# A change to a kernel

A Trainium2 kernel in raw Bass. Each change is traced through the code before it is run; then its result is given, and at the end why.

## The inputs

From the reference program:

~~~python
kernel_name = 'mk_xattn_ffn_d1_seqx_r8_b8fdf1'
~~~

The reference program's inputs, by name, type and shape:

~~~text
x: float32 [64, 64, 128]
ctx_1024: float32 [64, 64, 128]
L0_xattn_Wq: float32 [128, 128]
L0_xattn_bq: float32 [128]
L0_xattn_Wkv: float32 [256, 128]
L0_xattn_bkv: float32 [256]
L0_xattn_q_gamma: float32 [8]
L0_xattn_k_gamma: float32 [8]
L0_ffn_w1: float32 [128, 512]
L0_ffn_b1: float32 [512]
L0_ffn_w2: float32 [512, 128]
L0_ffn_b2: float32 [128]
~~~

## The kernel

This version passes the check below. Parts that the changes do not touch are left out, as marked.

~~~python
from contextlib import ExitStack
import numpy as np
import concourse.bass as bass
from concourse import mybir
F32 = mybir.dt.float32
F16 = mybir.dt.float16
I32 = mybir.dt.int32
ALU = mybir.AluOpType
ACT = mybir.ActivationFunctionType
AX = mybir.AxisListType
P = 128
BATCH, SEQ, DIM = 64, 64, 128
TOKENS = BATCH * SEQ
HEADS, DH = 16, 8
FF = 512
TILES = TOKENS // P
STEPS = TILES // 2
PAIRS = HEADS // 2
ROWS = 32
KT = HEADS * ROWS // P
SIDE = 2 * HEADS * ROWS
K_BASE = SIDE + ROWS
VW = 16
VB = 5
GT = 4
GROUPS = TILES // GT
GTOK = GT * P
CH = FF // P
UNITS = 2
UW = CH // UNITS * GTOK
SAFE_SCORE = 60.0
LOWEST_SHIFT = -60000.0
LN_EPS = 1e-5
RMS_EPS = 1.1920928955078125e-07
FIX = 256.0
ROUND = 12582912.0
SEG = 64
def xattn_ffn(nc, x_d, ctx_d, wq_d, bq_d, wkv_d, bkv_d, gq_d, gk_d, w1_d, b1_d, w2_d, b2_d, out_d):
    x_tok = x_d.rearrange("b n d -> (b n) d").rearrange("(t p) d -> p t d", p=P)
    c_tok = ctx_d.rearrange("b n d -> (b n) d").rearrange("(t p) d -> p t d", p=P)
    out_tok = out_d.rearrange("b n d -> (b n) d").rearrange("(t p) d -> p t d", p=P)
    wkv_v = wkv_d.rearrange("(c p) i -> p c i", p=P)
    w2_v = w2_d.rearrange("(c p) d -> p c d", p=P)
    def runs(n, count):
        return not isinstance(n, int) or 0 <= n < count
    ctx = ExitStack()
    with ctx:
        def sb(name, shape, dt=F32):
            return ctx.enter_context(nc.sbuf_tensor(name, shape, dt))
        def ps(name, shape, dt=F32):
            return ctx.enter_context(nc.psum_tensor(name, shape, dt))
        ident = sb("ident", [P, P])
        ident16 = sb("ident16", [P, P], F16)
        pick16 = sb("pick16", [P, P], F16)
        minus_half = sb("minus_half", [P, 4])
        rms_eps = sb("rms_eps", [P, 1])
        round_c = sb("round_c", [P, 1])
        round_out = sb("round_out", [P, 1])
        gelu_lo = sb("gelu_lo", [P, 1])
        gelu_hi = sb("gelu_hi", [P, 1])
        wq_raw = sb("wq_raw", [P, DIM])
        wq_c = sb("wq_c", [P, DIM])
        wkv_raw = sb("wkv_raw", [P, 2, DIM])
        wqT = sb("wqT", [P, DIM])
        wqgT = sb("wqgT", [P, DIM])
        wkT = sb("wkT", [P, HEADS, DH])
        wvT = sb("wvT", [P, 2, 4, 2, DH])
        bkv_rep = sb("bkv_rep", [P, 2 * DIM])
        bv_rep = sb("bv_rep", [P, 4, 2, DH])
        gq_rep = sb("gq_rep", [P, DH])
        gk_rep = sb("gk_rep", [P, DH])
        gqk = sb("gqk", [P, DH])
        w1 = sb("w1", [P, FF])
        w1_last = sb("w1_last", [P, FF])
        w2 = sb("w2", [P, CH, DIM])
        B_K, B_2, B_END = 0, DIM, 2 * DIM
        BR = 96
        b_rows = sb("b_rows", [BR, B_END])
        b_rest = sb("b_rest", [BR, B_END])
        b_parts = sb("b_parts", [P, B_END], F16)
        one_row = sb("one_row", [1, P])
        x_all = sb("x_all", [P, TOKENS])
        c_in = [sb(f"c_in{k}", [P, 2, DIM]) for k in range(2)]
        stats = [sb(f"stats{k}", [P, 4, 3]) for k in range(2)]
        stats_guard = sb("stats_guard", [P, 6])
        moments = sb("moments", [P, 1, 2])
        var_eps = sb("var_eps", [P, 4])
        rstd = [sb(f"rstd{k}", [P, 4]) for k in range(2)]
        xn2_all = sb("xn2_all", [P, TOKENS])
        xn = sb("xn", [P, 2, DIM])
        xcT = sb("xcT", [P, 2, 2, P])
        qk_sq = sb("qk_sq", [P, 2, 2, DIM])
        ms = sb("ms", [P, 4 * HEADS])
        ms_ln = sb("ms_ln", [P, 4 * HEADS])
        rms_inv = sb("rms_inv", [P, 4 * HEADS])
        qk_hat = sb("qk_hat", [P, 2, 2, DIM])
        parts = [sb(f"parts{k}", [P, 2 * K_BASE + 32], F16) for k in range(2)]
        def side(buf, which):
            return parts[buf][:, K_BASE * which:K_BASE * which + SIDE]
        def slot(buf, which, n):
            return side(buf, which).rearrange("p (g s d) -> p g s d", s=4, d=DH)[:, :, n, :]
        def both(buf, offset, stride):
            return parts[buf][:, offset:offset + 2 * stride].rearrange("p (w r) -> p w r", w=2)[:, :, 0:SIDE].rearrange(
                "p w (g s d) -> p w g s d", s=4, d=DH)
        high_slots = [both(buf, 0, K_BASE + DH)[:, :, :, 0:2, :] for buf in range(2)]
        low_slot = [both(buf, 2 * DH, K_BASE - 2 * DH)[:, :, :, 0, :] for buf in range(2)]
        partsT = [sb(f"partsT{buf}", [P, 2, 2, KT, P], F16) for buf in range(2)]
        probs = [[sb(f"probs{buf}{i}", [P, 2, 2, P]) for i in range(4)] for buf in range(2)]
        v_blank = sb("v_blank", [P, 2 * VW])
        v_blk = [sb(f"v_blk{k}", [P, 4, PAIRS, 2, VW]) for k in range(VB)]
        outT = sb("outT", [P, 2, 2, P])
        den_inv = sb("den_inv", [P, 2 * HEADS])
        attn = sb("attn", [P, 2 * DIM])
        gqk_sq = sb("gqk_sq", [P, DH])
        bound_sq = sb("bound_sq", [P, 1])
        minus_max = sb("minus_max", [P, TILES * HEADS], F16)
        row_max = sb("row_max", [P, 4, KT])
        x_guard = sb("x_guard", [P, DIM])
        c_guard = sb("c_guard", [P, DIM])
        xn_guard = sb("xn_guard", [P, 1, DIM])
        x2T = [sb(f"x2T{k}", [P, GTOK]) for k in range(2)]
        hz = [sb(f"hz{u}", [P, UW]) for u in range(UNITS)]
        seg0 = [sb(f"seg0{u}", [P, UW]) for u in range(UNITS)]
        frac = [sb(f"frac{u}", [P, UW], I32) for u in range(UNITS)]
        g_lo = [sb(f"g_lo{k}", [P, UW]) for k in range(3)]
        y_raw = [sb(f"y_raw{u}", [P, UW]) for u in range(UNITS)]
        act_q = [sb(f"act_q{u}", [P, UW // GTOK, GTOK]) for u in range(UNITS)]
        banks_p = ps("banks_p", [P, 2048])
# ... lines 129 to 136 left out
        def bank_s(i):
            return banks_s[i // 2][:, 512 * (i % 2):512 * (i % 2 + 1)]
        names = """wq_loaded wkv_loaded bq_loaded gammas_loaded bkv_loaded b2_loaded ffw_loaded b1_loaded identity_set identity_ready consts_set consts_ready
            pick_set one_set b_zeroed v_template v_cleared v_ones v_blanked parts_zeroed parts_cleared wq_centred wq_transposed wkv_transposed wq_ready wqg_ready w_ready setup_dve
            gqk_ready bk_ready b_ready ffn_ready
            x_loaded c_loaded c_free ln_stats ln_var ln_rstd xn_ready
            in_t in_t_copied qk_proj qk_squared ms_ready ms_logged rms_ready qk_normed
            hi_ready shift_ready lo_ready parts_t0 parts_t1 scores_ready probs_ready v_proj v_evac
            pv_done outT_copied out_back den_ready attn_ready x1_ready
            bound_sq_ready g_done g_loaded g_stats g_moments g_var g_rstd g_xn g_in_t g_in_copied
            g_qk g_squared g_ms g_logged g_rms g_normed  g_high g_parts_t g_parts_copied g_scores g_max
            ln2_stats xn2_ready x2_t x2_t_copied hz_first h_proj hz_ready
            seg_ready frac_ready glo_ready ghi_ready rise_ready slope_done gelu0_done gelu1_done actq0_ready actq1_ready
            actq0_used ff_proj ffr_ready y_ready y_stored tail_sum tail_act tail_proj tail_rounded tail_ready""".split()
        S = {n: ctx.enter_context(nc.semaphore(n)) for n in names}
        def wait(eng, name, value):
            if not isinstance(value, int) or value > 0:
                eng.wait_ge(S[name], value)
        def wait_alone(eng, name, value):
            wait(eng, name, value)
            if not isinstance(value, int):
                eng.nop(nofuse=True)
        block = ctx.enter_context(nc.Block())
        SAFE_BITS = int(np.float32((SAFE_SCORE / DH) ** 2).view(np.int32))
        def guarded(eng, tile_stages, before=None):
            eng.wait_ge(S["bound_sq_ready"], 1)
            bits = eng.value_load(bound_sq[0:1, 0:1].bitcast(I32))
            with eng.If(bits > SAFE_BITS):
                if before is not None:
                    before()
                with eng.Fori(0, TILES) as t:
                    tile_stages(t)
                eng.wait_ge(S["g_done"], TILES + 1)
        def tok(step_or_group, tile, tiles_per):
            return bass.ds((step_or_group * tiles_per + tile) * P, P)
        @block.sync
        def _(sp):
            def load_x(s):
                wait(sp, "x_loaded", s * 16)
                sp.dma_start(x_all[:, bass.ds(s * 2 * P, 2 * P)].rearrange("p (t d) -> p t d", t=2),
                             x_tok[:, bass.ds(s * 2, 2), :]).then_inc(S["x_loaded"], 16)
            def load_c(s, par):
                wait(sp, "c_loaded", s * 16)
                wait(sp, "c_free", s * 16 if not isinstance(s, int) or s > 1 else 0)
                sp.dma_start(c_in[par][:], c_tok[:, bass.ds(s * 2, 2), :]).then_inc(S["c_loaded"], 16)
            load_x(0)
            load_c(0, 0)
            for dst, src in ((gq_rep[:], gq_d), (gk_rep[:], gk_d)):
                sp.dma_start(dst, src.unsqueeze(0).to_broadcast([P, DH])).then_inc(S["gammas_loaded"], 16)
            sp.dma_start(bkv_rep[:], bkv_d.unsqueeze(0).to_broadcast([P, 2 * DIM])).then_inc(S["bkv_loaded"], 16)
            load_x(1)
            load_c(1, 1)
            sp.dma_start(b_rows[:, B_2:B_END], b2_d.unsqueeze(0).to_broadcast([BR, DIM])).then_inc(S["b2_loaded"], 16)
            load_x(2)
            load_x(3)
            def guard(t):
                sp.wait_ge(S["g_done"], t + 1)
                sp.dma_start(x_guard[:], x_tok[:, t, :]).then_inc(S["g_loaded"], 16)
                sp.dma_start(c_guard[:], c_tok[:, t, :]).then_inc(S["g_loaded"], 16)
            def turn_parts(s):
                sp.wait_ge(S["hi_ready"], s + 1)
                sp.wait_ge(S["shift_ready"], s + 1)
                sp.wait_ge(S["lo_ready"], s + 1)
                wait(sp, "scores_ready", 4 * (s - 1))
                for which in range(2):
                    sp.dma_start_transpose(partsT[s % 2][:, which, :, :, :].rearrange("p t k n -> p (t k) n"),
                                           side(s % 2, which)).then_inc(S[f"parts_t{s % 2}"], 16)
            guarded(sp, guard)
            load_c(2, 0)
            for s in range(STEPS):
# ... lines 207 to 212 left out
                if s == 4:
                    sp.dma_start(w1_last[:], w1_d[DIM - 1:DIM, :].to_broadcast([P, FF])).then_inc(S["ffw_loaded"], 16)
                if s == 5:
                    sp.dma_start(w2[:], w2_v).then_inc(S["ffw_loaded"], 16)
                if s == 9:
                    sp.wait_ge(S["ffn_ready"], 1)
                    sp.dma_start(w1[DIM - 1:DIM, :], b1_d.unsqueeze(0)).then_inc(S["b1_loaded"], 16)
                turn_parts(s)
            for g in range(0, GROUPS - 1):
                sp.wait_ge(S["y_ready"], g + 1)
                sp.dma_start(out_tok[:, bass.ds(g * GT, GT), :],
                             x_all[:, bass.ds(g * GTOK, GTOK)].rearrange("p (t d) -> p t d", t=GT)).then_inc(S["y_stored"], 16)
            t0 = TILES - GT
            sp.wait_ge(S["tail_ready"], 1)
            sp.dma_start(out_tok[:, t0:t0 + 2, :], x_all[:, P * t0:P * (t0 + 2)].rearrange("p (t d) -> p t d", t=2)).then_inc(S["y_stored"], 16)
            sp.wait_ge(S["tail_ready"], 2)
            sp.dma_start(out_tok[:, t0 + 2:t0 + 4, :], x_all[:, P * (t0 + 2):P * (t0 + 4)].rearrange("p (t d) -> p t d", t=2)).then_inc(S["y_stored"], 16)
            sp.wait_ge(S["y_stored"], 16 * (GROUPS + 1))
        @block.gpsimd
        def _(pool):
            g = nc.gpsimd
            g.memset(ident[:], 0.0).then_inc(S["identity_set"], 1)
            pool.wait_ge(S["identity_set"], 1)
            g.affine_select(out=ident[:], in_=ident[:], compare_op=ALU.not_equal, fill=1.0, base=0,
                            pattern=[[-1, P]], channel_multiplier=1).then_inc(S["identity_ready"], 1)
            g.memset(minus_half[:], -0.5).then_inc(S["consts_set"], 1)
            pool.wait_ge(S["consts_set"], 1)
            for k in range(2):
                g.memset(v_blk[k][:], 0.0).then_inc(S["v_cleared"], 1)
            pool.wait_ge(S["v_cleared"], 2)
            pool.wait_ge(S["v_template"], 3)
            for k in range(2):
                g.tensor_copy(v_blk[k][:].rearrange("p b q h e -> p (b q) h e")[:, :, :, DH],
                              v_blank[:].rearrange("p (h e) -> p h e", e=VW)[:, :, DH].unsqueeze(1).to_broadcast([P, 4 * PAIRS, 2])).then_inc(S["v_ones"], 1)
            def unit(out, x, mean, by, done):
                g.tensor_scalar(out[:, 0:DIM - 1], x[:, 0:DIM - 1], mean, by, ALU.subtract, ALU.mult).then_inc(S[done], 1)
            def norms(i):
                first, second = runs(i + 3, STEPS), runs(i - 3, STEPS)
                cols = slice(0 if first else 2, 4 if second else 2)
                st, rs = stats[i % 2], rstd[i % 2]
                if first:
                    wait(pool, "ln_stats", i + 4)
                if second:
                    wait(pool, "ln2_stats", i - 2)
                wait(pool, "ln_rstd", i + 3)
                wait(pool, "xn_ready", 2 * min(i + 2, STEPS))
                wait(pool, "xn2_ready", 2 * (i - 4))
                g.tensor_scalar(var_eps[:, cols], st[:, cols, 2], 1.0 / DIM, LN_EPS, ALU.mult, ALU.add).then_inc(S["ln_var"], 1)
                pool.wait_ge(S["ln_var"], i + 4)
                g.tensor_tensor(rs[:, cols], var_eps[:, cols], minus_half[:, cols], ALU.pow).then_inc(S["ln_rstd"], 1)
                if first:
                    wait(pool, "in_t", i + 3)
                pool.wait_ge(S["ln_rstd"], i + 4)
                for t in range(2):
                    if first:
                        unit(xn[:, t, :], x_all[:, tok(i + 3, t, 2)], st[:, t, 1:2], rs[:, t:t + 1], "xn_ready")
                for t in range(2):
                    if second:
                        unit(xn2_all[:, tok(i - 3, t, 2)], x_all[:, tok(i - 3, t, 2)], st[:, 2 + t, 1:2], rs[:, 2 + t:3 + t], "xn2_ready")
            def shift(s):
                if s == 0:
                    pool.wait_ge(S["parts_zeroed"], 6)
                wait(pool, f"parts_t{s % 2}", 32 * (s // 2))
                g.tensor_copy(slot(s % 2, 0, 3)[:, :, 0].rearrange("p (t k i) -> p t k i", t=2, i=4),
                              minus_max[:, s * 2 * HEADS:(s + 1) * 2 * HEADS].rearrange("p (t i k) -> p t k i", t=2, i=4)).then_inc(S["shift_ready"], 1)
            def lows(s):
                wait(pool, "hi_ready", s + 1)
                wait(pool, f"parts_t{s % 2}", 32 * (s // 2))
                g.tensor_tensor(low_slot[s % 2], qk_hat[:].rearrange("p w t (h d) -> p w (t h) d", d=DH), high_slots[s % 2][:, :, :, 0, :],
                                ALU.subtract).then_inc(S["lo_ready"], 1)
            def residual(s):
                wait(pool, "attn_ready", s + 1)
                xs = x_all[:, bass.ds(s * 2 * P, 2 * P)]
                g.tensor_tensor(xs, xs, attn[:], ALU.add).then_inc(S["x1_ready"], 1)
            def step(i):
                if runs(i - 3, STEPS) and i < STEPS - 2:
                    residual(i - 3)
                if runs(i + 1, STEPS):
                    shift(i + 1)
                    lows(i + 1)
                if runs(i - 3, STEPS) and i >= STEPS - 2:
                    residual(i - 3)
                norms(i)
            step(-3)
            g.tensor_copy(ident16[:], ident[:]).then_inc(S["consts_ready"], 1)
            def clear_parts():
                pool.wait_ge(S["parts_zeroed"], 6)
                g.memset(parts[0][:], 0.0).then_inc(S["parts_cleared"], 1)
                pool.wait_ge(S["parts_cleared"], 1)
                g.memset(slot(0, 1, 3)[:, :, 0], 1.0).then_inc(S["parts_cleared"], 1)
            def guard(t):
                wait_alone(pool, "g_moments", t + 1)
                g.tensor_scalar(var_eps[:, 0:1], moments[:, :, 1], 1.0, LN_EPS, ALU.mult, ALU.add).then_inc(S["g_var"], 1)
                pool.wait_ge(S["g_var"], t + 1)
                g.tensor_tensor(rstd[0][:, 0:1], var_eps[:, 0:1], minus_half[:, 0:1], ALU.pow).then_inc(S["g_rstd"], 1)
                wait_alone(pool, "g_rstd", t + 1)
                unit(xn_guard[:, 0, :], x_guard[:], moments[:, 0, 0:1], rstd[0][:, 0:1], "g_xn")
            guarded(pool, guard, clear_parts)
            for i in range(-2, STEPS + 1):
                step(i)
            def f_interpolate(gr, u):
                n = UNITS * gr + u
                wait(pool, "slope_done", n + 1)
                if gr + 1 < GROUPS:
                    wait(pool, "frac_ready", n + UNITS + 1)
                else:
                    wait(pool, "actq1_ready", gr)
                g.tensor_tensor(y_raw[u][:], g_lo[n % 3][:], y_raw[u][:], ALU.add).then_inc(S[f"gelu{u}_done"], 1)
            step(STEPS + 1)
            for gr in range(GROUPS - 1):
                f_interpolate(gr, 0)
                if gr == 0:
                    step(STEPS + 2)
                f_interpolate(gr, 1)
            f_interpolate(GROUPS - 1, 0)
        @block.scalar
        def _(act):
            a = nc.scalar
            act.dma_start(wkv_raw[:], wkv_v).then_inc(S["wkv_loaded"], 16)
            act.dma_start(wq_raw[:], wq_d).then_inc(S["wq_loaded"], 16)
            act.dma_start(wq_c[:, DIM - 1:DIM], bq_d.unsqueeze(1)).then_inc(S["bq_loaded"], 16)
            a.preload_act_table_set("natural_log_exp_and_others")
            def blank_v(k):
                if k == 2:
                    act.wait_ge(S["v_template"], 3)
                a.activation(v_blk[k][:].rearrange("p b q h e -> p (b q) (h e)"),
                             v_blank[:].unsqueeze(1).to_broadcast([P, 4 * PAIRS, 2 * VW]), ACT.Copy).then_inc(S["v_blanked"], 1)
            def copy_in(s):
                wait(act, "in_t", s + 1)
                wait(act, "v_proj", s)
                a.activation(xcT[:].rearrange("p a t n -> p (a t n)"), bank_in, ACT.Copy).then_inc(S["in_t_copied"], 1)
            def square(s):
                wait(act, "qk_proj", s + 1)
                wait(act, "ms_ready", s)
                a.activation(qk_sq[:].rearrange("p w t d -> p (w t d)"), bank_qk, ACT.Square).then_inc(S["qk_squared"], 1)
            def rms(s):
                wait(act, "ms_ready", s + 1)
                a.activation(ms_ln[:], ms[:], ACT.Ln, bias=rms_eps[:], scale=1.0 / DH).then_inc(S["ms_logged"], 1)
                wait(act, "ms_logged", s + 1)
                wait(act, "qk_normed", s)
                a.activation(rms_inv[:], ms_ln[:], ACT.Exp, scale=-0.5).then_inc(S["rms_ready"], 1)
            def copy_outT(s):
                wait(act, "pv_done", s + 1)
                wait(act, "out_back", s)
                a.activation(outT[:].rearrange("p t g n -> p (t g n)"), bank_o, ACT.Copy).then_inc(S["outT_copied"], 1)
            def exps(s, i):
                wait(act, "scores_ready", 4 * s + i + 1)
                wait(act, "pv_done", s - 1)
                a.activation(probs[s % 2][i][:].rearrange("p t g n -> p (t g n)"), bank_s(i), ACT.Exp).then_inc(S["probs_ready"], 1)
            def step(i):
                if runs(i - 1, STEPS):
                    exps(i - 1, 0)
                    exps(i - 1, 1)
                if runs(i + 2, STEPS):
                    copy_in(i + 2)
                if runs(i - 1, STEPS):
                    exps(i - 1, 2)
                if runs(i - 2, STEPS):
                    copy_outT(i - 2)
                if runs(i - 1, STEPS):
                    exps(i - 1, 3)
                if runs(i + 2, STEPS):
                    square(i + 2)
                if runs(i + 2, STEPS):
                    rms(i + 2)
            act.wait_ge(S["setup_dve"], 5)
            for k in range(2, 4):
                blank_v(k)
            def guard(t):
                act.wait_ge(S["g_in_t"], t + 1)
                a.activation(xcT[:, :, 0, :], bank_in[:, 0:2 * P].rearrange("p (a n) -> p a n", a=2), ACT.Copy).then_inc(S["g_in_copied"], 1)
                act.wait_ge(S["g_qk"], t + 1)
                a.activation(qk_sq[:, 0, :, :], bank_qk.rearrange("p (w r) -> p w r", w=2)[:, :, 0:DIM], ACT.Square).then_inc(S["g_squared"], 1)
                act.wait_ge(S["g_ms"], t + 1)
                a.activation(ms_ln[:, 0:2 * HEADS], ms[:, 0:2 * HEADS], ACT.Ln, bias=rms_eps[:], scale=1.0 / DH).then_inc(S["g_logged"], 1)
                act.wait_ge(S["g_logged"], t + 1)
                a.activation(rms_inv[:, 0:2 * HEADS], ms_ln[:, 0:2 * HEADS], ACT.Exp, scale=-0.5).then_inc(S["g_rms"], 1)
                act.wait_ge(S["g_parts_t"], t + 1)
                a.activation(partsT[0][:, :, 0, :, :].rearrange("p w k n -> p w (k n)"), bank_turn.rearrange("p (w r) -> p w r", w=2), ACT.Copy).then_inc(S["g_parts_copied"], 1)
# ... lines 392 to 398 left out
            def copy_x2(gr):
                wait(act, "x2_t", gr + 1)
                wait(act, "h_proj", UNITS * (gr - 1))
                a.activation(x2T[gr % 2][:], bank_in, ACT.Copy, scale=FIX).then_inc(S["x2_t_copied"], 1)
            def round_hidden(gr, u):
                n = UNITS * gr + u
                wait(act, "h_proj", n + 1)
                wait(act, "frac_ready", n - 1)
                a.activation(hz[u][:], banks_s[u][:], ACT.Identity, bias=round_c[:]).then_inc(S["hz_ready"], 1)
            def gelu_low(gr, u):
                n = UNITS * gr + u
                wait(act, "seg_ready", n + 1)
                if n >= 3:
                    wait(act, f"gelu{(n - 3) % 2}_done", (n - 3) // 2 + 1)
                a.activation(g_lo[n % 3][:], seg0[u][:], ACT.Gelu, bias=gelu_lo[:], scale=1.0 / FIX).then_inc(S["glo_ready"], 1)
            def gelu_high(gr, u):
                n = UNITS * gr + u
                wait(act, "slope_done", n)
                if n == 0:
                    act.wait_ge(S["hz_first"], 2)
                a.activation(g_hi, seg0[u][:], ACT.Gelu, bias=gelu_hi[:], scale=1.0 / FIX).then_inc(S["ghi_ready"], 1)
            def round_out_ff(gr):
                wait(act, "ff_proj", gr + 1)
                a.activation(bank_o, bank_o, ACT.Identity, bias=round_out[:]).then_inc(S["ffr_ready"], 1)
            def unit(stage, n):
                if n < UNITS * GROUPS:
                    stage(n // UNITS, n % UNITS)
            def group(gr):
                n = UNITS * gr
                unit(gelu_high, n + 1)
                unit(gelu_low, n + 2)
                unit(round_hidden, n + 3)
                if gr >= 1:
                    round_out_ff(gr - 1)
                unit(gelu_high, n + 2)
                unit(gelu_low, n + 3)
                unit(round_hidden, n + 4)
                if gr + 3 < GROUPS:
                    copy_x2(gr + 3)
# ... lines 438 to 457 left out
            for half in range(2):
                act.wait_ge(S["tail_proj"], half + 1)
                y = banks_s[0][:, GTOK * half:GTOK * half + 2 * DIM]
                a.activation(y, y, ACT.Identity, bias=round_out[:]).then_inc(S["tail_rounded"], 1)
        @block.vector
        def _(dve):
            v = nc.vector
            for dst, value in ((rms_eps, RMS_EPS), (round_c, ROUND), (round_out, ROUND / FIX),
                               (gelu_lo, -ROUND / FIX), (gelu_hi, (SEG - ROUND) / FIX)):
                v.memset(dst[:], value).then_inc(S["setup_dve"], 1)
            v.memset(one_row[:], 1.0).then_inc(S["one_set"], 1)
            for ones in (xn[:, :, DIM - 1], xn_guard[:, :, DIM - 1], xn2_all[:].rearrange("p (t d) -> p t d", d=DIM)[:, :, DIM - 1]):
                v.memset(ones, 1.0).then_inc(S["setup_dve"], 1)
            v.memset(v_blank[:], 0.0).then_inc(S["v_template"], 1)
            for buf in range(2):
                for which in range(2):
                    v.memset(slot(buf, which, 3), 0.0).then_inc(S["parts_zeroed"], 1)
            v.memset(pick16[:], 0.0).then_inc(S["pick_set"], 1)
            v.memset(b_parts[:], 0.0).then_inc(S["b_zeroed"], 1)
            dve.wait_ge(S["v_template"], 1)
            for half in range(2):
                at = VW * half + DH
                v.memset(v_blank[64 * half:64 * half + 64, at:at + 1], 1.0).then_inc(S["v_template"], 1)
            dve.wait_ge(S["parts_zeroed"], 4)
            for buf in range(2):
                v.memset(slot(buf, 1, 3)[:, :, 0], 1.0).then_inc(S["parts_zeroed"], 1)
            dve.wait_ge(S["pick_set"], 1)
            for part in range(3):
                v.memset(pick16[32 * part:32 * part + 1, :], 1.0).then_inc(S["consts_ready"], 1)
            v.memset(minus_max[:], 0.0).then_inc(S["g_done"], 1)
            def by_token(s):
                return x_all[:, bass.ds(s * 2 * P, 2 * P)].rearrange("p (t d) -> p d t", t=2)
            def ln_statistics(s):
                wait(dve, "x_loaded", (s + 1) * 16)
                wait(dve, "xn_ready", 2 * (s - 1))
                v.bn_stats(stats[(s - 3) % 2][:, 0:2, :].rearrange("p t e -> p (t e)"), by_token(s)).then_inc(S["ln_stats"], 1)
            def ln2_statistics(s):
                wait(dve, "x1_ready", s + 1)
                wait(dve, "xn2_ready", 2 * (s - 1))
                v.bn_stats(stats[(s + 3) % 2][:, 2:4, :].rearrange("p t e -> p (t e)"), by_token(s)).then_inc(S["ln2_stats"], 1)
            def mean_square(s):
                wait(dve, "qk_squared", s + 1)
                wait(dve, "ms_logged", s)
                v.tensor_reduce(ms[:], qk_sq[:].rearrange("p w t (h d) -> p (w t h) d", d=DH), AX.X, ALU.add).then_inc(S["ms_ready"], 1)
            def normalise(s):
                wait(dve, "rms_ready", s + 1)
                wait(dve, "v_proj", s + 1)
                wait(dve, "lo_ready", s)
                wait(dve, "hi_ready", s)
                v.tensor_tensor(qk_hat[:].rearrange("p w t (h d) -> p w (t h) d", d=DH),
                                qg_k.rearrange("p w (e d) -> p w e d", d=DH),
                                rms_inv[:].rearrange("p (w e) -> p w e", w=2).unsqueeze(3).to_broadcast([P, 2, 2 * HEADS, DH]), ALU.mult).then_inc(S["qk_normed"], 1)
            def highs(s):
                wait(dve, "qk_normed", s + 1)
                wait(dve, f"parts_t{s % 2}", 32 * (s // 2))
                hat = qk_hat[:].rearrange("p w t (h d) -> p w (t h) d", d=DH)
                v.tensor_copy(high_slots[s % 2], hat.unsqueeze(3).to_broadcast([P, 2, 2 * HEADS, 2, DH])).then_inc(S["hi_ready"], 1)
            def bias_v(s):
                wait(dve, "v_proj", s + 1)
                wait(dve, "pv_done", s - VB + 1)
                if s < 2:
                    dve.wait_ge(S["v_ones"], 2)
                else:
                    wait(dve, "v_blanked", min(s - 1, VB - 2))
                for half in range(2):
                    rows = slice(64 * half, 64 * half + 64)
                    v.tensor_tensor(v_blk[s % VB][rows, :, :, half, 0:DH],
                                    bank_x[rows, 0:4 * 64].rearrange("p (b q d) -> p b q d", b=4, d=DH),
                                    bv_rep[rows, :, :, :].rearrange("p i g d -> p (i g) d").unsqueeze(1).to_broadcast([64, 4, PAIRS, DH]),
                                    ALU.add).then_inc(S["v_evac"], 1)
            def heads_out(s):
                wait(dve, "out_back", s + 1)
                wait(dve, "x1_ready", s)
                o = bank_o.rearrange("p (c e) -> p c e", e=VW)
                v.reciprocal(den_inv[:], o[:, :, DH]).then_inc(S["den_ready"], 1)
                wait(dve, "den_ready", s + 1)
                v.tensor_tensor(attn[:].rearrange("p (c d) -> p c d", d=DH), o[:, :, 0:DH],
                                den_inv[:].unsqueeze(2).to_broadcast([P, 2 * HEADS, DH]), ALU.mult).then_inc(S["attn_ready"], 1)
            def step(i):
                if runs(i + 1, STEPS):
                    normalise(i + 1)
                    highs(i + 1)
                if runs(i - 3, STEPS):
                    ln2_statistics(i - 3)
                if runs(i + 4, STEPS):
# ... lines 543 to 557 left out
            dve.wait_ge(S["gammas_loaded"], 32)
            v.scalar_tensor_tensor(gqk[:], gq_rep[:], float(DH) ** -0.5, gk_rep[:], ALU.mult, ALU.mult).then_inc(S["gqk_ready"], 1)
            dve.wait_ge(S["wq_transposed"], 1)
            for gg in range(2):
# ... lines 562 to 564 left out
            def setup(instruction, then=True):
                nonlocal done
                instruction.then_inc(S["setup_dve"], 1)
                done += 1
                if then:
                    dve.wait_ge(S["setup_dve"], done)
            def bias_parts(cols, stage, ready):
                if stage == 0:
                    setup(v.tensor_copy(b_parts[0:BR, cols], b_rows[:, cols]))
                elif stage == 1:
                    setup(v.tensor_tensor(b_rest[0:64, cols], b_rows[0:64, cols], b_parts[0:64, cols], ALU.subtract))
                elif stage == 2:
                    setup(v.tensor_copy(b_parts[0:64, cols], b_rest[0:64, cols]))
                elif stage == 3:
                    setup(v.tensor_tensor(b_rest[0:32, cols], b_rest[0:32, cols], b_parts[0:32, cols], ALU.subtract))
                else:
                    v.tensor_copy(b_parts[0:32, cols], b_rest[0:32, cols]).then_inc(S[ready], 1)
            dve.wait_ge(S["gqk_ready"], 1)
            setup(v.tensor_tensor(gqk_sq[:], gqk[:], gqk[:], ALU.mult), then=False)
            dve.wait_ge(S["wq_ready"], 2)
            v.tensor_tensor(wqgT[:].rearrange("p (h d) -> p h d", d=DH), wqT[:].rearrange("p (h d) -> p h d", d=DH),
                            gqk[:].unsqueeze(1).to_broadcast([P, HEADS, DH]), ALU.mult).then_inc(S["wqg_ready"], 1)
            dve.wait_ge(S["setup_dve"], done)
            v.tensor_reduce(bound_sq[:], gqk_sq[:], AX.X, ALU.max).then_inc(S["bound_sq_ready"], 1)
            ln_statistics(1)
            dve.wait_ge(S["bkv_loaded"], 16)
# ... lines 591 to 601 left out
            def guard(t):
# ... lines 603 to 606 left out
                dve.wait_ge(S["g_squared"], t + 1)
                v.tensor_reduce(ms[:, 0:2 * HEADS], qk_sq[:, 0, :, :].rearrange("p q (h d) -> p (q h) d", d=DH), AX.X, ALU.add).then_inc(S["g_ms"], 1)
                dve.wait_ge(S["g_rms"], t + 1)
                hat = qk_hat[:, 0, :, :].rearrange("p t (h d) -> p (t h) d", d=DH)
                v.tensor_tensor(qk_hat[:, 0, :, :].rearrange("p t (h d) -> p t h d", d=DH),
                                qg_k[:, :, 0:DIM].rearrange("p w (e d) -> p w e d", d=DH),
                                rms_inv[:, 0:2 * HEADS].rearrange("p (w e) -> p w e", w=2).unsqueeze(3).to_broadcast([P, 2, HEADS, DH]), ALU.mult).then_inc(S["g_normed"], 1)
                dve.wait_ge(S["g_normed"], t + 1)
                dve.wait_ge(S["parts_cleared"], 2)
                for which in range(2):
                    v.tensor_copy(slot(0, which, 1)[:, 0:HEADS, :], hat[:, HEADS * which:HEADS * which + HEADS, :]).then_inc(S["g_high"], 1)
                dve.wait_ge(S["g_scores"], t + 1)
                for j in range(2):
                    v.tensor_reduce(row_max[:, 2 * j:2 * j + 2, :],
                                    banks_s[j][:].rearrange("p (i k n) -> p i k n", i=2, n=64)[:, :, 0:KT, :],
                                    AX.X, ALU.max).then_inc(S["g_max"], 1)
                dve.wait_ge(S["g_max"], 2 * t + 2)
                v.tensor_scalar(minus_max[:, bass.ds(t * HEADS, HEADS)], row_max[:].rearrange("p i k -> p (i k)"),
                                -1.0, LOWEST_SHIFT, ALU.mult, ALU.max).then_inc(S["g_done"], 1)
            guarded(dve, guard)
            step(-2)
# ... lines 628 to 643 left out
            def round_first(u):
                dve.wait_ge(S["h_proj"], u + 1)
                v.tensor_scalar(hz[u][:], g_hi, ROUND, None, ALU.add).then_inc(S["hz_first"], 1)
            def f_segment(gr, u):
                n = UNITS * gr + u
                dve.wait_ge(S["hz_first"], min(n + 1, UNITS))
                wait(dve, "hz_ready", n + 1 - UNITS)
                wait(dve, "ghi_ready", n - 1)
                wait(dve, "glo_ready", n - 1)
                v.tensor_scalar(seg0[u][:].bitcast(I32), hz[u][:].bitcast(I32), -SEG, None, ALU.bitwise_and).then_inc(S["seg_ready"], 1)
            def f_fraction(gr, u):
                n = UNITS * gr + u
                wait(dve, "slope_done", n - 1)
                v.tensor_scalar(frac[u][:], hz[u][:].bitcast(I32), SEG - 1, None, ALU.bitwise_and).then_inc(S["frac_ready"], 1)
            def f_rise(gr, u):
                n = UNITS * gr + u
                wait(dve, "ghi_ready", n + 1)
                wait(dve, "glo_ready", n + 1)
                v.tensor_tensor(g_hi, g_hi, g_lo[n % 3][:], ALU.subtract).then_inc(S["rise_ready"], 1)
            def f_slope(gr, u):
                n = UNITS * gr + u
                wait(dve, "rise_ready", n + 1)
                wait(dve, "frac_ready", n + 1)
                wait(dve, f"actq{u}_ready", gr)
                v.scalar_tensor_tensor(y_raw[u][:], g_hi, 1.0 / SEG, frac[u][:], ALU.mult, ALU.mult).then_inc(S["slope_done"], 1)
            def f_round(gr, u):
                wait(dve, f"gelu{u}_done", gr + 1)
                wait(dve, ("actq0_used", "ff_proj")[u], gr)
                v.tensor_scalar(act_q[u][:].rearrange("p c n -> p (c n)"), y_raw[u][:], ROUND / FIX, ROUND / FIX, ALU.add, ALU.subtract).then_inc(S[f"actq{u}_ready"], 1)
            def f_out(gr):
                wait(dve, "ffr_ready", gr + 1)
                xs = x_all[:, gr * GTOK:(gr + 1) * GTOK]
                v.scalar_tensor_tensor(xs, bank_o, ROUND / FIX, xs, ALU.subtract, ALU.add).then_inc(S["y_ready"], 1)
            def group(gr):
                f_rise(gr, 0)
# ... lines 679 to 715 left out
            for c in range(2):
                cols = slice(GTOK * c, GTOK * c + GTOK)
                v.tensor_tensor(y_raw[1][:, cols], lo[:, cols], y_raw[1][:, cols], ALU.add).then_inc(S["tail_sum"], 1)
            for c in range(2):
                dve.wait_ge(S["tail_sum"], c + 1)
                v.tensor_scalar(act_q[1][:, c, :], y_raw[1][:, GTOK * c:GTOK * c + GTOK], ROUND / FIX, ROUND / FIX,
                                ALU.add, ALU.subtract).then_inc(S["tail_act"], 1)
            f_out(last - 1)
            for half in range(2):
                dve.wait_ge(S["tail_rounded"], half + 1)
                xs = x_all[:, last * GTOK + 2 * DIM * half:last * GTOK + 2 * DIM * half + 2 * DIM]
                v.scalar_tensor_tensor(xs, banks_s[0][:, GTOK * half:GTOK * half + 2 * DIM], ROUND / FIX, xs,
                                       ALU.subtract, ALU.add).then_inc(S["tail_ready"], 1)
        @block.tensor
        def _(pe):
            t_ = nc.tensor
            pe.wait_ge(S["identity_ready"], 1)
            def warm(times):
                for _ in range(times):
                    t_.matmul(banks_s[1][:, 0:512], ident[:], ident[:].unsqueeze(1).to_broadcast([P, 4, P]), start=True, stop=True)
            warm(1)
            pe.wait_ge(S["wkv_loaded"], 16)
# ... lines 738 to 743 left out
            warm(1)
            def bias(bank, b0, width, times):
                t_.matmul(bank.rearrange("p (t d) -> p t d", t=times), pick16[:],
                          b_parts[:, b0:b0 + width].unsqueeze(1).to_broadcast([P, times, width]), start=True, stop=False)
            def transpose_in(s):
                wait(pe, "c_loaded", (s + 1) * 16)
                wait(pe, "in_t_copied", s)
                for t in range(2):
                    last = t_.transpose(bank_in[:, P * (2 + t):P * (3 + t)], c_in[s % 2][:, t, :], ident[:])
                last.then_inc(S["c_free"], 32 if s == 0 else 16)
                wait(pe, "xn_ready", 2 * (s + 1))
                for t in range(2):
                    last = t_.transpose(bank_in[:, P * t:P * t + P], xn[:, t, :], ident[:])
                last.then_inc(S["in_t"], 1)
            def project(s):
                wait(pe, "qk_normed", s)
                wait(pe, "v_evac", 2 * s)
                wait(pe, "in_t_copied", s + 1)
# ... lines 762 to 766 left out
                if not early:
                    bias(bank_qk[:, 2 * DIM:4 * DIM], B_K, DIM, 2)
                for t in range(2):
                    last = t_.matmul(bank_qk[:, DIM * (2 + t):DIM * (3 + t)], xcT[:, 1, t, :], wkT[:].rearrange("p h d -> p (h d)"),
                                     start=(early and t == 0), stop=(not early and t == 1))
                if early:
# ... lines 773 to 775 left out
                    last = t_.matmul(bank_qk[:, 2 * DIM:4 * DIM].rearrange("p (t d) -> p t d", t=2), one_row[:],
                                     b_rows[0:1, B_K:B_K + DIM].unsqueeze(1).to_broadcast([1, 2, DIM]), start=False, stop=True)
                last.then_inc(S["qk_proj"], 1)
                for t in range(2):
# ... lines 780 to 786 left out
            def scores(s, t):
                wait(pe, f"parts_t{s % 2}", 32 * (s // 2 + 1))
                for i in range(4):
# ... lines 790 to 792 left out
                    for k in range(KT):
                        half, gg = k % 2, k // 2
                        for b in range(2):
                            cols, c0 = slice(64 * b, 64 * b + 64), (2 * t + gg) * P + 64 * b
                            last = t_.matmul(bank_s(i)[64 * half:64 * half + 64, c0:c0 + 64],
                                             partsT[s % 2][rg, 1, t, k, cols], partsT[s % 2][rg, 0, t, k, cols],
                                             start=True, stop=True, tile_position=(ROWS * i, 64 * half))
                    if t == 1:
# ... lines 801 to 816 left out
            def out_back(s):
                wait(pe, "outT_copied", s + 1)
                for a in range(4):
                    last = t_.transpose(bank_o[:, P * a:P * a + P], outT[:, a // 2, a % 2, :], ident[:])
                last.then_inc(S["out_back"], 1)
# ... lines 822 to 838 left out
            def guard(t):
# ... lines 840 to 857 left out
                for i in range(4):
                    rg = slice(ROWS * i, ROWS * i + ROWS)
                    for k in range(KT):
                        for b in range(2):
                            cols = slice(64 * b, 64 * b + 64)
                            last = t_.matmul(bank_s(i)[cols, 64 * k:64 * k + 64], partsT[0][rg, 0, 0, k, cols], partsT[0][rg, 1, 0, k, cols],
                                             start=True, stop=True, tile_position=(ROWS * i, 64 * b))
# ... lines 865 to 868 left out
            def transpose_x2(gr):
                wait(pe, "xn2_ready", 4 * (gr + 1))
                if gr == 0:
                    pe.wait_ge(S["in_t_copied"], STEPS)
                wait(pe, "x2_t_copied", gr)
                for t in range(GT):
                    last = t_.transpose(bank_in[:, P * t:P * t + P], xn2_all[:, (GT * gr + t) * P:(GT * gr + t + 1) * P], ident[:])
                last.then_inc(S["x2_t"], 1)
            def hidden(gr, u):
                n = UNITS * gr + u
                wait(pe, "x2_t_copied", gr + 1)
                wait(pe, "hz_ready", n - 1 - UNITS)
                for c in range(CH // UNITS):
                    f0 = P * (CH // UNITS * u + c)
                    last = t_.matmul(banks_s[u][:, GTOK * c:GTOK * (c + 1)], w1[:, f0:f0 + P], x2T[gr % 2][:], start=True, stop=True)
                last.then_inc(S["h_proj"], 1)
# ... lines 885 to 898 left out
            def group(gr):
                if gr >= 1:
                    down(gr - 1, 1)
                if gr + 2 < GROUPS:
                    hidden(gr + 2, 0)
                if gr + 3 < GROUPS:
                    transpose_x2(gr + 3)
                down(gr, 0)
                if gr + 2 < GROUPS:
                    hidden(gr + 2, 1)
            def hidden_first(u):
                wait(pe, "hz_first", u)
                for c in range(CH // UNITS):
                    f0 = P * (CH // UNITS * u + c)
                    last = t_.matmul((bank_x, bank_qk)[c], w1[:, f0:f0 + P], x2T[0][:], start=True, stop=True)
                last.then_inc(S["h_proj"], 1)
            def pv(s):
                for t in range(2):
                    times_v(s, t)
# ... lines 918 to 920 left out
            pe.wait_ge(S["b1_loaded"], 16)
            pe.wait_ge(S["qk_normed"], STEPS)
            pe.wait_ge(S["v_evac"], 2 * STEPS)
            pe.wait_ge(S["x2_t_copied"], 1)
# ... lines 925 to 950 left out
            def out_tile(t):
                c0 = GTOK * (t // 2) + DIM * (t % 2)
                return banks_s[0][:, c0:c0 + DIM]
# ... lines 954 to 964 left out
_INS = ['x', 'ctx_1024', 'L0_xattn_Wq', 'L0_xattn_bq', 'L0_xattn_Wkv', 'L0_xattn_bkv', 'L0_xattn_q_gamma',
        'L0_xattn_k_gamma', 'L0_ffn_w1', 'L0_ffn_b1', 'L0_ffn_w2', 'L0_ffn_b2']
_OUTS = [((BATCH, SEQ, DIM), 'float32')]
def kernel(**inputs):
# ... lines 969 to 974 left out
    for name in _INS:
        a = _np.ascontiguousarray(inputs[name])
        arrays[f"in_{name}_dram"] = a
        args.append(nc.dram_tensor(f"in_{name}_dram", a.shape, _mybir.dt.from_np(a.dtype), kind="ExternalInput").ap())
    for i, (shape, dtype) in enumerate(_OUTS):
        dt = _mybir.dt.from_np(_np.dtype(dtype))
        args.append(nc.dram_tensor(f"out_{i}_dram", shape, dt, kind="ExternalOutput").ap())
# ... lines 982 to 985 left out
~~~

## The check

Each version is built for the chip and then run in the instruction-level simulator with its race detector on. The run must end, and the outputs must be finite and agree with the reference within bounds. A version can fail by a data race, a semaphore race, a deadlock, NaN or inf, wrong values, a read of memory that it has not written, or a refusal by the build. The simulator fills memory that was never written with NaN and refuses most reads of bytes that still belong to an earlier tile.

## Change 1, to the kernel above

~~~diff
--- before.py
+++ after.py
@@ -30,6 +30,7 @@
 UW = CH // UNITS * GTOK
 SAFE_SCORE = 60.0
 LOWEST_SHIFT = -60000.0
+RC = 4 * HEADS + 4
 LN_EPS = 1e-5
 RMS_EPS = 1.1920928955078125e-07
 FIX = 256.0
@@ -41,6 +42,8 @@
     out_tok = out_d.rearrange("b n d -> (b n) d").rearrange("(t p) d -> p t d", p=P)
     wkv_v = wkv_d.rearrange("(c p) i -> p c i", p=P)
     w2_v = w2_d.rearrange("(c p) d -> p c d", p=P)
+    def with_rms(i):
+        return 1 <= i <= STEPS - 3
     def runs(n, count):
         return not isinstance(n, int) or 0 <= n < count
     ctx = ExitStack()
@@ -90,9 +93,9 @@
         xn = sb("xn", [P, 2, DIM])
         xcT = sb("xcT", [P, 2, 2, P])
         qk_sq = sb("qk_sq", [P, 2, 2, DIM])
-        ms = sb("ms", [P, 4 * HEADS])
-        ms_ln = sb("ms_ln", [P, 4 * HEADS])
-        rms_inv = sb("rms_inv", [P, 4 * HEADS])
+        ms = sb("ms", [P, RC])
+        ms_ln = sb("ms_ln", [P, RC])
+        rms_inv = sb("rms_inv", [P, RC])
         qk_hat = sb("qk_hat", [P, 2, 2, DIM])
         parts = [sb(f"parts{k}", [P, 2 * K_BASE + 32], F16) for k in range(2)]
         def side(buf, which):
@@ -254,15 +257,23 @@
                     wait(pool, "ln_stats", i + 4)
                 if second:
                     wait(pool, "ln2_stats", i - 2)
-                wait(pool, "ln_rstd", i + 3)
                 wait(pool, "xn_ready", 2 * min(i + 2, STEPS))
                 wait(pool, "xn2_ready", 2 * (i - 4))
-                g.tensor_scalar(var_eps[:, cols], st[:, cols, 2], 1.0 / DIM, LN_EPS, ALU.mult, ALU.add).then_inc(S["ln_var"], 1)
-                pool.wait_ge(S["ln_var"], i + 4)
-                g.tensor_tensor(rs[:, cols], var_eps[:, cols], minus_half[:, cols], ALU.pow).then_inc(S["ln_rstd"], 1)
-                if first:
-                    wait(pool, "in_t", i + 3)
-                pool.wait_ge(S["ln_rstd"], i + 4)
+                if with_rms(i):
+                    rs = rms_inv[:, 4 * HEADS:RC]
+                    wait(pool, "ms_logged", i + 2)
+                    g.tensor_scalar(ms[:, 4 * HEADS + cols.start:4 * HEADS + cols.stop], st[:, cols, 2], DH / DIM, DH * (LN_EPS - RMS_EPS),
+                                    ALU.mult, ALU.add).then_inc(S["ln_var"], 1)
+                    if first:
+                        wait(pool, "in_t", i + 3)
+                    pool.wait_ge(S["rms_ready"], i + 3)
+                else:
+                    g.tensor_scalar(var_eps[:, cols], st[:, cols, 2], 1.0 / DIM, LN_EPS, ALU.mult, ALU.add).then_inc(S["ln_var"], 1)
+                    pool.wait_ge(S["ln_var"], i + 4)
+                    g.tensor_tensor(rs[:, cols], var_eps[:, cols], minus_half[:, cols], ALU.pow).then_inc(S["ln_rstd"], 1)
+                    if first:
+                        wait(pool, "in_t", i + 3)
+                    pool.wait_ge(S["ln_rstd"], i + 4 if i < 1 else i + 4 - (STEPS - 3))
                 for t in range(2):
                     if first:
                         unit(xn[:, t, :], x_all[:, tok(i + 3, t, 2)], st[:, t, 1:2], rs[:, t:t + 1], "xn_ready")
@@ -347,10 +358,17 @@
                 a.activation(qk_sq[:].rearrange("p w t d -> p (w t d)"), bank_qk, ACT.Square).then_inc(S["qk_squared"], 1)
             def rms(s):
                 wait(act, "ms_ready", s + 1)
-                a.activation(ms_ln[:], ms[:], ACT.Ln, bias=rms_eps[:], scale=1.0 / DH).then_inc(S["ms_logged"], 1)
+                cols = 4 * HEADS
+                if with_rms(s - 2):
+                    cols = RC if s >= 5 else RC - 2
+                    wait(act, "ln_var", s + 2)
+                a.activation(ms_ln[:, 0:cols], ms[:, 0:cols], ACT.Ln, bias=rms_eps[:], scale=1.0 / DH).then_inc(S["ms_logged"], 1)
                 wait(act, "ms_logged", s + 1)
                 wait(act, "qk_normed", s)
-                a.activation(rms_inv[:], ms_ln[:], ACT.Exp, scale=-0.5).then_inc(S["rms_ready"], 1)
+                if with_rms(s - 2):
+                    wait(act, "xn_ready", 2 * min(s + 1, STEPS))
+                    wait(act, "xn2_ready", 2 * (s - 5))
+                a.activation(rms_inv[:, 0:cols], ms_ln[:, 0:cols], ACT.Exp, scale=-0.5).then_inc(S["rms_ready"], 1)
             def copy_outT(s):
                 wait(act, "pv_done", s + 1)
                 wait(act, "out_back", s)
@@ -498,7 +516,7 @@
             def mean_square(s):
                 wait(dve, "qk_squared", s + 1)
                 wait(dve, "ms_logged", s)
-                v.tensor_reduce(ms[:], qk_sq[:].rearrange("p w t (h d) -> p (w t h) d", d=DH), AX.X, ALU.add).then_inc(S["ms_ready"], 1)
+                v.tensor_reduce(ms[:, 0:4 * HEADS], qk_sq[:].rearrange("p w t (h d) -> p (w t h) d", d=DH), AX.X, ALU.add).then_inc(S["ms_ready"], 1)
             def normalise(s):
                 wait(dve, "rms_ready", s + 1)
                 wait(dve, "v_proj", s + 1)
@@ -506,7 +524,7 @@
                 wait(dve, "hi_ready", s)
                 v.tensor_tensor(qk_hat[:].rearrange("p w t (h d) -> p w (t h) d", d=DH),
                                 qg_k.rearrange("p w (e d) -> p w e d", d=DH),
-                                rms_inv[:].rearrange("p (w e) -> p w e", w=2).unsqueeze(3).to_broadcast([P, 2, 2 * HEADS, DH]), ALU.mult).then_inc(S["qk_normed"], 1)
+                                rms_inv[:, 0:4 * HEADS].rearrange("p (w e) -> p w e", w=2).unsqueeze(3).to_broadcast([P, 2, 2 * HEADS, DH]), ALU.mult).then_inc(S["qk_normed"], 1)
             def highs(s):
                 wait(dve, "qk_normed", s + 1)
                 wait(dve, f"parts_t{s % 2}", 32 * (s // 2))
~~~

### Trace

1. Hunks in order.
 - `RC = 4 * HEADS + 4` = 68.
 - `with_rms(i)` is true for 1 <= i <= 13 (STEPS = 16).
 - `ms`, `ms_ln`, `rms_inv` grow from 64 to 68 fp32 columns.
 - Pool `norms`: the wait `ln_rstd` i+3 goes. For i in 1..13 the variance goes to `ms[:, 64+...]` (`ln_var`), there is no `pow`, `rs` becomes `rms_inv[:, 64:68]`, and the waits are `ms_logged` and `rms_ready`. The other branch keeps the old code with a new `ln_rstd` count.
 - ACT `rms`: `cols` is 64, 66 or 68, with new waits on `ln_var`, `xn_ready` and `xn2_ready`.
 - DVE: `mean_square` and `normalise` are sliced to 0:64.

2. Space and shapes. Three tensors grow by 16 bytes each, so a sum is not needed. `mean_square` writes 2*2*16 = 64 columns into `ms[:, 0:64]`. `normalise` reads `rms_inv[:, 0:64]` as (2, 32), as before. The guard uses 0:32 of these buffers and `rstd[0]`, which are unaffected. The new Pool operands are all SBUF, which GPSIMD may access.

3. Arithmetic. Pool writes M2*(8/128) + 8*(1e-5 - RMS_EPS). ACT takes Ln(ms/8 + RMS_EPS) = Ln(M2/128 + 1e-5), then Exp(-0.5 * that). This is the same reciprocal root as `pow`. The Trainium skill page "ScalarE: Activation LUTs" puts measured exp error at up to 165 ULP, about 2e-5 relative, and lists ln and exp in one set. FFN rounding to 1/256 may flip a few elements by one step; that is a small deviation, since the rounding points are otherwise unchanged.

4. Are the new `ms` columns written before ACT reads them? `rms(s)` pairs with `norms(s-2)`.
 - s=3: i=1, `first` is true and `second` is false (i-3 = -2), so Pool writes 64:66. ACT uses RC-2 = 66 columns.
 - s=4: the same.
 - s=5: i=3, `cols` = 0:4, Pool writes 64:68 and ACT reads 68.
 - s=8: i=6, all four.
 - s=15: i=13, `first` is false, Pool writes 66:68. Columns 64:66 hold the values of i=12, which are initialised and positive, and their outputs are unused.
 No unwritten byte is read.

5. Does `wait(act, "ln_var", s + 2)` name the right increment? Every `norms` from -3 gives one `ln_var`, so `norms(i)` brings it to i+4 = s+2. At s=3 it is 5, from i=-3..1. At s=15 it is 17, from i=13. Correct.

6. Can Pool overwrite `ms[64:68]` while ACT still reads it? Pool waits `ms_logged` i+2, the increment of `rms(i+1)`, the preceding Ln. For i=1 that is 3 and for i=13 it is 15. The next `norms` is held likewise. DVE writes only 0:64. No overlap.

7. Does Pool read `rms_inv` in time? `wait_ge(S["rms_ready"], i + 3)` is the Exp of s = i+2, which gives s+1 = i+3. At i=1 that is 4 and at i=13 it is 16. The unit for xn reads columns 64 and 65, and the one for xn2 reads 66 and 67. Ordered.

8. Can the next Exp overwrite `rms_inv[64:68]` under Pool's units? The readers before `rms(s)` are those of `norms(s-3)`. Its xn index is s, so its count is 2(s+1); ACT waits `2 * min(s + 1, STEPS)`. Its xn2 index is s-6, so its count is 2(s-5), which is the ACT value. For s=15 these are 32 and 20, where `norms(12)` writes xn 15 and xn2 9. Exact. `norms(13)` reads after the last Exp, and nothing rewrites the buffer.

9. `ms_ln` between one Exp and the next Ln, both on ACT: is it ordered? Ln(s) waits `ms_ready` s+1, and DVE has waited `rms_ready` in `normalise(s-1)`. The place of `mean_square` in DVE `step` is left out, but that order is the same for columns 0:64. For the new columns there is also a printed chain: `ln_var` s+2 comes from `norms(s-2)`, issued after `norms(s-3)` waited `rms_ready` s (for s >= 4). For s=3, Exp(2) wrote no new column and read only 0:64; `lows(2)` in Pool `step(1)` waits `hi_ready` 3, hence `highs(2)` and `rms_ready` 3, before `norms(1)`. Closed.

10. Removed wait on `ln_rstd` i+3, which guarded `var_eps`. Each fallback `norms` still waits for its own `pow` before its units. Counts: i=-3..0 give 1..4, matching i+4. The rms steps add none. i=14 gives 5, and the formula gives 18-13 = 5; i=18 gives 9, formula 9. Thus `norms(i)` in the fallback starts with the previous `pow` complete, and `norms(14)` finds `var_eps` idle since i=0. The guard's use of `var_eps` is fenced by `g_done`.

11. Removed `ln_var` wait on Pool: do two `ln_var` increments stay ordered? `norms(i)` waits `rms_ready` i+3, whose Exp follows ACT's wait on `ln_var` i+4. So the next increment comes after. `norms(14)` waits `ln_var` 18 itself. No semaphore race.

12. Stats buffers: can DVE overwrite `stats` before Pool's scaled read? `ln_statistics` waits `xn_ready` 2(s-1) and `ln2_statistics` waits `xn2_ready` 2(s-1). Those units now come after `rms_ready`, which comes after `ln_var`, so the stats read is complete. The mean columns are read by the units themselves.

13. Deadlock, middle trip i=6. ACT `rms(8)` waits `ln_var` 10 from Pool `norms(6)`. Pool first does `residual(3)` (attn 4), `shift(7)` and `lows(7)` (`hi_ready` 8, from `rms(7)`), then waits `ln_stats` 10 and `ln2_stats` 4. `residual(3)` needs `out_back(3)`, fed by `copy_outT(3)` in ACT `step(5)`. `ln_statistics(9)` needs `xn_ready` 16, from `norms(5)`, which needs `rms(7)`. All lie earlier in ACT order. `ms_logged` 8 is `rms(7)` as well.

14. The new edge is xn(i+3) waiting for `rms(i+2)`, hence for `project(i+2)`. If PE issued `transpose_in(9)` ahead of `project(8)`, or ahead of scores or pv work that ACT needs before `rms(8)`, there would be a cycle. PE's `step` is left out, so its order cannot be settled. What is printed does not force the bad order: `transpose_in(9)` waits `in_t_copied` 9, which is also what `project(8)` needs, so the projection can go first. Nothing printed closes a loop.

15. First and last edges. At i=1, `rms(3)` needs `norms(1)`: `ln_stats` 5, with no ln2 part. At i=13, `residual(10)` still precedes `norms(13)`. `norms(14)` has no dependence on ACT. No cycle appears.

16. Weighing. No printed line yields a race, an unwritten read, a miscount or an illegal operand. The riskiest new access is ACT's Exp over `rms_inv[:, 64:68]` against Pool's units, closed by `wait(act, "xn_ready", 2 * min(s + 1, STEPS))` and its `xn2_ready` partner. The residual risks are a PE order in unseen lines (deadlock) and slightly different rounding. The forecast is a pass.

Verdict before the run: it passes the check (chance of passing: 82 in 100).

### Result

The version passed the check. It also gave the right result on a Trainium2 chip.

## Why change 1 passed

A near version read memory that it had not written, or went out of bounds:

~~~text
RuntimeError: Attempt to read data for sbuf tensor ms (id: 48) accessed memory that's partially uninitialized
~~~

From that version to this one:

~~~diff
--- before.py
+++ after.py
@@ -361,5 +361,5 @@
                 cols = 4 * HEADS
                 if with_rms(s - 2):
-                    cols = RC
+                    cols = RC if s >= 5 else RC - 2
                     wait(act, "ln_var", s + 2)
                 a.activation(ms_ln[:, 0:cols], ms[:, 0:cols], ACT.Ln, bias=rms_eps[:], scale=1.0 / DH).then_inc(S["ms_logged"], 1)
~~~

The risky spot is the first joint logarithm. Pool's `norms(i)` writes `ms` columns 64:66 when `first` holds and 66:68 when `second` holds, and `second` needs i - 3 >= 0. With `with_rms` true from i = 1, `norms(1)` and `norms(2)` write 64:66 alone; 66:68 are first written by `norms(3)`. ACT's `rms(s)` pairs with `norms(s - 2)`, so `rms(3)` and `rms(4)` must stop at column 66. `cols = RC if s >= 5 else RC - 2` does that: 66 columns, then 68 from s = 5. `wait(act, "ln_var", s + 2)` places the matching Pool write before the Ln.

The near version used `cols = RC` there. Its `ms[:, 0:cols]` covered 66:68, which nobody had written, and the simulator called `ms` "partially uninitialized". The message gives no trip; likely it is `rms(3)`, the first with `with_rms(s - 2)` true. The rule comes from the check's text and the message: every byte that this Ln reads must have been written. At the other end, s = 15 reads 64:66 left by `norms(12)`: stale but written, and no later unit uses the results.

Reuse of `rms_inv[:, 64:68]` is kept by ACT's waits on `xn_ready` and `xn2_ready`, which for each s match the units of `norms(s - 3)`.

The trace in hindsight. Step 4 decided it: it ran i = 1, 3 and 13 and matched written columns to `cols`, the very place where the near version failed. Step 13 is false in "`xn_ready` 16, from `norms(5)`, which needs `rms(7)`": count 16 covers units 0 to 7, so it comes from `norms(4)`, which needs `rms(6)`. Step 15 is false in "`norms(14)` has no dependence on ACT": it waits `ln2_stats` 12, fed by `residual(11)` and so by ACT's `copy_outT(11)`; only a direct wait is absent. Steps 9 and 14 touch the left-out DVE and PE step order, and both say so. The pass settles the deadlock doubt of step 14, and the check's bounds and the chip's right result settle the accuracy doubt of step 3.

To carry over. When one instruction is widened to carry columns from a second pipeline, list for each early and late trip which of those columns the producer has written, and compare that with the width read on the same trip.
